# A change to a kernel

A Trainium2 kernel in raw Bass. Each change is traced through the code before it is run; then its result is given, and at the end why.

## The inputs

From the reference program:

~~~python
kernel_name = 'mk_gnn_resnorm_d1_gnn_r8_35aaa1'
_drawn_inputs = setup_inputs
def setup_inputs(seed: int=0):
    np.random.seed(seed)
    _w = jnp.asarray
    def _rec_inputs():
        import jax
        import jax.numpy as jnp
        _gk = jax.random.key(seed)
        x = -0.0005121 + 1.001 * jax.random.normal(jax.random.fold_in(_gk, 1), (6250, 64), jnp.float32)
        src = jax.random.randint(jax.random.fold_in(_gk, 2), (200000,), 0, 6250, jnp.int32)
        dst = jax.random.randint(jax.random.fold_in(_gk, 3), (200000,), 0, 6250, jnp.int32)
        _o = jnp.argsort(dst, stable=True)
        src = src[_o]
        dst = dst[_o]
        edge_attr_64 = -9.77346e-05 + 0.999888 * jax.random.normal(jax.random.fold_in(_gk, 12), (200000, 64), jnp.float32)
        return (x, src, dst, edge_attr_64)
    x, src, dst, edge_attr_64 = _rec_inputs()
    def _L0_gnn_setup():
        import jax, jax.numpy as jnp
        import numpy as np
        N_NODES = 6250
        N_EDGES = 100000
        D_EDGE = 64
        D_NODE = 64
        D_IN = 2 * D_EDGE + D_NODE
        D_HID = 256
        D_OUT = 64
        key = jax.random.key(seed)
        ks = jax.random.split(key, 6)
        node_feat = jax.random.normal(ks[0], (N_NODES, D_NODE), dtype=jnp.float32)
        edge_feat = jax.random.normal(ks[1], (N_EDGES, D_EDGE), dtype=jnp.float32)
        senders = jax.random.randint(ks[2], (N_EDGES,), 0, N_NODES, dtype=jnp.int32)
        receivers = jax.random.randint(ks[3], (N_EDGES,), 0, N_NODES, dtype=jnp.int32)
        W1 = jax.random.normal(ks[4], (D_IN, D_HID), dtype=jnp.float32) * (1.0 / np.sqrt(D_IN))
        b1 = jnp.zeros((D_HID,), dtype=jnp.float32)
        W2 = jax.random.normal(ks[5], (D_HID, D_OUT), dtype=jnp.float32) * (1.0 / np.sqrt(D_HID))
        b2 = jnp.zeros((D_OUT,), dtype=jnp.float32)
        return {'node_feat': node_feat, 'edge_feat': edge_feat, 'senders': senders, 'receivers': receivers, 'W1': W1, 'b1': b1, 'W2': W2, 'b2': b2}
    _L0_gnn_all = _L0_gnn_setup()
    _L0_gnn_in = {k: v for k, v in _L0_gnn_all.items() if k in ('W1', 'b1', 'W2', 'b2')}
    del _L0_gnn_all
    return {'x': x, 'src': src, 'dst': dst, 'edge_attr_64': edge_attr_64, 'L0_gnn_W1': _L0_gnn_in['W1'], 'L0_gnn_b1': _L0_gnn_in['b1'], 'L0_gnn_W2': _L0_gnn_in['W2'], 'L0_gnn_b2': _L0_gnn_in['b2']}
def setup_inputs(seed=0):
    import zlib
    import numpy as np
    out = dict(_drawn_inputs(seed))
    spreads = {'L0_gnn_b1': (0.0, 0.355), 'L0_gnn_b2': (0.0, 0.281)}
    factors = {}
    for name, (base, spread) in spreads.items():
        noise = np.random.default_rng([zlib.crc32(name.encode()), seed]).standard_normal(out[name].shape)
        drawn = base * np.exp(spread * noise) if base else spread * noise
        out[name] = jnp.asarray(drawn.astype(out[name].dtype))
    for name, factor in factors.items():
        out[name] = (out[name] * factor).astype(out[name].dtype)
    return out
~~~

## The kernel

This version passes the check below. Parts that the changes do not touch are left out, as marked.

~~~python
from contextlib import ExitStack
import concourse.bass as bass
from concourse import mybir
from concourse.alu_op_type import AluOpType as ALU
N_NODES = 6250
N_EDGES = 200000
D = 64
D_HID = 256
P = 128
EPS = 1e-05
COLS = 16
QUAD = 4
# ... lines 13 to 23 left out
assert N_CHUNKS % 2 == 0 and LAST_EDGES % HALF == 0 and PAD <= LAST_EDGES and 0 < LAST_PARTS < P
# ... lines 25 to 28 left out
assert TABLE_ROWS >= N_NODES + P and TABLE_ROWS % P == 0
# ... lines 30 to 33 left out
assert NT % (2 * GT) == 0
FIRST = 2
MINIS = 3
MINI = 4
SHARE = MINIS * MINI
SHARE_FROM = COLS - SHARE
SLOTS = P // 2
GROUP_NODES = 448
SLOT_GROUPS = -(-N_NODES // GROUP_NODES)
NODE_PAIRS = SLOT_GROUPS // 2
PAIR_NODES = 2 * GROUP_NODES
SLOT_COLS = SLOT_GROUPS * SLOTS
# ... lines 46 to 48 left out
SHARE_CHUNKS = N_CHUNKS - FIRST - SUMS
SHARE_PAIRS = SHARE_CHUNKS // 2
TILES = SHARE_CHUNKS * MINIS
# ... lines 52 to 59 left out
for u in range(SUMS + 1):
    lo, hi = max(a for a in SUM_AT if a <= u), min(a for a in SUM_AT if a >= u)
    SUM_FROM.append(SUM_AT[lo] + (SUM_AT[hi] - SUM_AT[lo]) * (u - lo) // max(1, hi - lo) // 2 * 2)
assert len(GROUP_ENDS) == NODE_PAIRS - 1 and SUM_FROM == sorted(SUM_FROM)
# ... lines 64 to 75 left out
BATCHES_OF_RANKS = 2
BATCH_CHUNKS = SHARE_CHUNKS // BATCHES_OF_RANKS
BATCH_TILES = BATCH_CHUNKS * MINIS
RANKS = SLOT_GROUPS * BATCH_TILES
assert SLOT_GROUPS % 2 == 0 and PAIR_NODES == SLOT_COLS and SHARE_CHUNKS % BATCHES_OF_RANKS == 0
assert FIRST % 2 == 0 and SHARE_CHUNKS % 2 == 0 and TILES % ROUND == 0 and OH_BUFS % ROUND == 0 and TILES % 2 == 0 and RANKS <= 4 * 512
assert NODE_PAIRS % 2 == 1 and SLOT_GROUPS * GROUP_NODES <= TABLE_ROWS
assert SHARE_FROM == QUAD == OUT_TABLES and COLS % OUT_TABLES == 0
CODE = 0x3000
POW = 60
def build(nc, x, src, dst, edges, w1, b1, w2, b2, consts, out):
# ... lines 87 to 92 left out
    fp16 = mybir.dt.float16
# ... lines 94 to 96 left out
    with ExitStack() as ctx:
        def sb(name, shape, dt=fp32):
            return ctx.enter_context(nc.sbuf_tensor(name, shape, dt))
        def ps(name, shape):
            return ctx.enter_context(nc.psum_tensor(name, shape, fp32))
        def sem(name):
            return ctx.enter_context(nc.semaphore(name))
        cst = sb("cst", [P, 3 * P + 4 + SLOT_COLS + NODE_PAIRS + SLOT_GROUPS])
        ident = cst[:, 0:P]
# ... lines 106 to 112 left out
        group_slot = cst[:, 3 * P + 3 + SLOT_COLS + NODE_PAIRS:3 * P + 3 + SLOT_COLS + NODE_PAIRS + SLOT_GROUPS]
        minus_limit = cst[:, 3 * P + 3 + SLOT_COLS + NODE_PAIRS + SLOT_GROUPS:]
        iota_h = sb("iota_h", [P, SLOT_COLS], fp16)
        iota_rows = sb("iota_rows", [P, HOT // HOT_ROW, HOT_ROW + 2], fp16)
        above_bf = sb("above_bf", [P, P], bf16)
        nothing = sb("nothing", [P, 6 * D], bf16)
        ones_bf = sb("ones_bf", [P, P], bf16)
        slot = sb("slot", [P, SHARE_CHUNKS + 1, SHARE])
        share_nodes = sb("share_nodes", [P, SHARE_CHUNKS + 1, SHARE, 2], bf16)
        fullest = sb("fullest", [P, 1])
        over = sb("over", [P, 2])
# ... lines 124 to 129 stand in the diff
        cols_code = [sb(f"cols_code{n}", [P, N_CHUNKS, COLS], i16) for n in range(2)]
        cols_f = [sb(f"cols_f{n}", [P, N_CHUNKS, COLS]) for n in range(2)]
        lowest = sb("lowest", [N_CHUNKS, HALVES])
        highest = sb("highest", [N_CHUNKS, HALVES])
        wide = sb("wide", [N_CHUNKS, HALVES])
        diag = sb("diag", [N_CHUNKS, HALVES, N_CHUNKS])
        base = sb("base", [P, HALVES, N_CHUNKS])
        rel = sb("rel", [P, N_CHUNKS, COLS], bf16)
        win_at = sb("win_at", [1, 1 + N_CHUNKS, HALVES], i32)
# ... lines 139 to 164 left out
        with ExitStack() as early:
# ... lines 166 to 168 left out
            share_f = sb_early("share_f", [P, MINI, TILES])
            node_i = sb_early("node_i", [P, MINI, TILES], i32)
            slot_row = sb_early("slot_row", [1, SLOT_GROUPS, BATCH_TILES], bf16)
            from_group = sb_early("from_group", [P, MINI, SLOT_GROUPS + 1, BATCH_TILES], bf16)
            in_group = sb_early("in_group", [P, MINI, SLOT_GROUPS, BATCH_TILES], bf16)
            before = sb_early("before", [P, MINI, SLOT_GROUPS, BATCH_TILES], bf16)
            counts = sb_early("counts", [P, SLOT_GROUPS, BATCH_TILES], bf16)
            with ExitStack() as first:
                rows_i = [first.enter_context(nc.sbuf_tensor("rows_i0", [N_CHUNKS, CHUNK], i32)), rows_i1]
                rows_f = [first.enter_context(nc.sbuf_tensor(f"rows_f{n}", [N_CHUNKS, CHUNK], fp32)) for n in range(2)]
# ... lines 179 to 187 stand in the diff
                return middle.enter_context(nc.sbuf_tensor(name, shape, dt))
            with ExitStack() as sharing:
                to_slot = [sharing.enter_context(nc.sbuf_tensor(f"to_slot{m}", [P, MINI, SLOT_COLS], bf16)) for m in range(MINIS)]
                slots_out = [sharing.enter_context(nc.sbuf_tensor(f"slots_out{b}", [P, NODE_PAIRS, MINIS, SLOT_W], bf16))
                             for b in range(2)]
            to_node = sb_middle("to_node", [P, OH_BUFS, HOT], bf16)
            apart = sb_middle("apart", [P, APARTS, HOT], bf16)
            slot_rel = [sb_middle(f"slot_rel{r}", [P, PART_TILES]) for r in range(RING)]
            halves_sum = [sb_middle(f"halves_sum{k}", [P, HOT]) for k in range(4)]
            used = (OH_BUFS + APARTS) * HOT // 2 + RING * PART_TILES + 4 * HOT
            sb_middle("end_sharing", [P, MINIS * MINI * SLOT_COLS // 2 + NODE_PAIRS * MINIS * SLOT_W - used])
# ... lines 199 to 208 left out
        sb("room", [P, CHUNK + 2 * MINI * TILES + (3 * MINI * RANKS + MINI * BATCH_TILES + 2 * RANKS) // 2
                    + max(3 * CHUNK, (MINI + 1) * RANKS // 2)])
        psum = ps("psum", [P, 8, 512])
        bank = [psum[:, n, :] for n in range(8)]
        ps_nodes = bank[0]
        ps_pay = bank[1]
        ps_win = [[bank[2 + b][D * h:D * (h + 1), 0:WINDOW] for h in range(HALVES)] for b in range(2)]
        ps_share = bank[4:8]
        ps_y = bank[2:4]
        ps_back = [bank[2 + b][:, 2 * P:4 * P] for b in range(2)]
        ps_hid = [bank[4 + 2 * b:6 + 2 * b] for b in range(2)]
        ps_fold = [bank[n][D:2 * D, 0:HOT] for n in (3, 2)]
        all_ranks = psum[:, 4:8, :].rearrange("p a k -> p (a k)")[:, 0:RANKS]
        s_cst = sem("s_cst")
        s_row = [sem(f"s_row{n}") for n in range(2)]
        s_w = sem("s_w")
        s_x = sem("s_x")
# ... lines 226 to 234 stand in the diff
        s_pad = sem("s_pad")
        s_pre = sem("s_pre")
        s_tp = sem("s_tp")
        s_te = sem("s_te")
        s_b = sem("s_b")
        s_f = [sem(f"s_f{n}") for n in range(2)]
        s_codes = sem("s_codes")
        s_rows_code = [sem(f"s_rows_code{n}") for n in range(2)]
        s_rows_rest = sem("s_rows_rest")
        s_over = sem("s_over")
# ... lines 245 to 291 left out
        s_o = sem("s_o")
        s_y = sem("s_y")
        s_half = sem("s_half")
        s_yT = sem("s_yT")
        s_yTs = sem("s_yTs")
        s_st = sem("s_st")
        s_ag = sem("s_ag")
        s_mv = sem("s_mv")
        s_rs = sem("s_rs")
        s_ln = sem("s_ln")
# ... lines 302 to 311 stand in the diff
            def __init__(self, n, cols=COLS, window=False, share=False, sums=False, only=0):
                self.n, self.cols, self.window, self.share, self.sums, self.only = n, cols, window, share, sums, only
                self.quads = [(QUAD * q, min(QUAD, cols - QUAD * q)) for q in range(-(-cols // QUAD))]
        EARLY = Mode(0, window=True)
        SHARING = Mode(0, SHARE_FROM, window=True, share=True)
        SUMMING = Mode(0, window=True, sums=True)
        BY_DST = Mode(1)
        SHARE_BY_SRC = Mode(0, only=SHARE_FROM)
        END_SHARE = FIRST + SHARE_CHUNKS
        SCATTERED = 16 * ((SHARE_FROM * SHARE_CHUNKS + COLS * (N_CHUNKS - SHARE_CHUNKS)) // OUT_TABLES + 1)
        assert END_SHARE % 2 == 0
# ... lines 323 to 334 left out
        def early_chunks(chunk):
            for b in range(FIRST):
                chunk(b, 0, b, EARLY, None)
        def sharing_loop(e, chunk, apart=0, between=None):
            def pair(i):
                for b in range(2):
                    chunk(2 * i + b + FIRST, i + FIRST // 2, b, SHARING, 2 * i + b)
            with e.Fori(0, SHARE_PAIRS - apart) as i:
                pair(i)
            for i in range(apart):
                between(i)
                pair(SHARE_PAIRS - apart + i)
        def is_final(c):
            return isinstance(c, int) and c == N_CHUNKS - 1
        def summing_loop(e, chunk):
            for u in range(SUMS):
                c = END_SHARE + u
                chunk(c, c // 2, c % 2, SUMMING, u)
# ... lines 353 to 359 left out
        CHUNK_ROUNDS = MINIS * ROUNDS
        BANKS = len(ps_share)
        assert CHUNK_ROUNDS == MINIS * QUADS and ROUNDS % BANKS == 0
# ... lines 363 to 395 left out
        def _(e):
# ... lines 397 to 418 left out
            def step(c, i, b, mode, at):
                if not (isinstance(c, int) and c + 2 >= N_CHUNKS):
                    e.wait_ge(s_rest, c + 3)
                    load_chunk(c + 2, b)
                if mode.share:
                    e.wait_ge(s_slot_ev, CHUNK_ROUNDS * (at + 1) + BANKS)
                    e.dma_start(slot_tab[:, :, bass.ds(at * (MINIS * SLOT_W), MINIS * SLOT_W)].rearrange("g p w -> p g w"),
                                slots_out[b][:, :, :, :].rearrange("p g m w -> p g (m w)")).then_inc(s_slot_out[b], 16)
                if mode is SUMMING:
                    for k in range(RING, PARTS * NODE_PAIRS):
                        if SUM_FROM[at] < first_tile(k - RING + 1) <= SUM_FROM[at + 1]:
                            e.wait_ge(s_tile, first_tile(k - RING + 1) + OH_BUFS)
                            load_part(k // PARTS, k % PARTS)
            for b in range(2):
                load_chunk(b, b)
            early_chunks(step)
# ... lines 435 to 443 left out
            def first_pieces(i):
                assert PART_FROM[RING] <= MINIS * 2 * (SHARE_PAIRS // 2)
# ... lines 446 to 454 left out
            sharing_loop(e, step, apart=RING * PIECES // 2, between=first_pieces)
# ... lines 456 to 461 left out
            summing_loop(e, step)
# ... lines 463 to 473 left out
            e.wait_ge(s_pre, PRE_FLAG)
# ... lines 475 to 503 left out
        def _(e):
# ... lines 505 to 514 left out
            def add_chunk(c, i, b, mode, at):
                e.wait_ge(s_tgt, c + 1)
                for t in range(mode.cols):
# ... lines 518 to 520 left out
                    if mode.window:
# ... lines 522 to 525 left out
                        e.indirect_dma_start(out_tab, at, payload[b][:, t, :], None,
                                             element_offset=k * TABLE_ROWS * D, compute_op=ALU.add).then_inc(s_tab[k], 16)
                    else:
                        e.wait_ge(s_in, 16 * (COLS * (c - N_CHUNKS) + t + 1))
                        e.nop(nofuse=True)
                        e.indirect_dma_start(in_tab if mode is BY_DST else out_tab, at, payload[b][:, t, :], None,
                                             compute_op=ALU.add).then_inc(s_in, 16)
# ... lines 533 to 538 left out
            sharing_loop(e, add_chunk)
# ... lines 540 to 543 left out
            e.wait_ge(s_pre, PRE_FLAG)
# ... lines 545 to 566 left out
        def _(e):
            e.dma_start(cst[:, :], consts).then_inc(s_cst, 16)
            e.wait_ge(s_pre, 1)
            e.sem_inc(s_ev, 2)
            def code_rows(n, q):
                code, own = quad_rows(n, q)
                e.activation(code, own, ACT.Copy, bias=float(CODE)).then_inc(s_rows_code[n], 1)
            for n in range(2):
                e.wait_ge(s_row[n], 64)
                e.activation(rows_f[n][:, :], rows_i[n][:, :], ACT.Copy).then_inc(s_f[n], 1)
                if n == 0:
                    code_rows(0, 0)
            for w, (n, a, z) in enumerate(TBATCH):
                e.wait_ge(s_tp, w + 1)
                e.activation(cols_f[n][:, :, a:z].rearrange("p c j -> p j c"),
                             bank[w % 4][:, 0:(z - a) * N_CHUNKS].rearrange("p (j c) -> p j c", c=N_CHUNKS),
                             ACT.Copy).then_inc(s_te, 1)
            def split_hi(i, c, b):
                e.wait_ge(s_feat[b], 32 * (i + 1))
                e.wait_ge(s_quad, QUADS * c + 1)
                e.activation(parts[b][:, :, 1:1 + D], feat[b][:, :, :], ACT.Copy).then_inc(s_hi, 1)
            def put_nodes(s, b):
                e.activation(parts[b][:, SHARE_FROM:COLS, 1 + 3 * D:1 + SLOT_W],
                             share_nodes[:, bass.ds(s, 1), :, :].rearrange("p a k w -> p (a k) w"),
                             ACT.Copy).then_inc(s_nodes_in, 1)
            def split_mid(c, b):
                e.wait_ge(s_rest, c + 3)
                e.activation(parts[b][:, :, 1 + D:1 + 2 * D], rest[:, :, :], ACT.Copy).then_inc(s_mid, 1)
            def slots(i, s, b, rounds):
                for r in rounds:
# ... lines 597 to 601 left out
                    e.activation(slots_out[b][:, g:g + n, m, :],
                                 ps_share[r % BANKS][:, 0:n * SLOT_W].rearrange("p (g w) -> p g w", w=SLOT_W),
                                 ACT.Copy).then_inc(s_slot_ev, 1)
            def chunk(c, i, b, mode, at, ahead=True):
# ... lines 606 to 609 left out
                for q in range(QUADS):
                    if q < len(mode.quads):
# ... lines 612 to 616 left out
                        e.activation(payload[b][:, t:t + n, :], quad[:, :, 1:D + 1], ACT.Copy)
# ... lines 618 to 625 left out
                    if mode.share:
# ... lines 627 to 629 left out
                        rounds = range(MINIS * q, MINIS * q + MINIS)
# ... lines 631 to 663 left out
            def flush(g):
# ... lines 665 to 668 left out
                for k in range(4):
                    last = e.activation(halves_sum[k][:, :], ps_share[k][:, 0:HOT], ACT.Copy)
                    if k % 2:
                        last.then_inc(s_flush, 1)
            def put_sums(g, h, c):
                e.wait_ge(s_fold, 2 * g + (h + 2))
                e.activation(aggT[D:2 * D, bass.ds(g * PAIR_NODES + GROUP_NODES * h, GROUP_NODES)], ps_fold[c % 2],
                             ACT.Copy).then_inc(s_folded, 1)
            def prologue(pair):
                split_hi(pair, 2 * pair, 0)
                split_mid(2 * pair, 0)
# ... lines 680 to 682 left out
            e.activation(share_f[:, :, :].rearrange("p k (c m) -> p k c m", m=MINIS),
                         cols_f[0][:, FIRST:END_SHARE, SHARE_FROM:COLS].rearrange("p c (m k) -> p k c m", m=MINIS),
                         ACT.Copy).then_inc(s_share_f, 1)
            split_mid(0, 0)
            early_chunks(chunk)
            for q in range(QUADS):
                code_rows(1, q)
            for n in range(BATCHES_OF_RANKS):
                for j, (a, w) in enumerate(RANK_PIECES):
# ... lines 692 to 697 stand in the diff
            summing_loop(e, chunk)
            flush(NODE_PAIRS - 1)
            e.wait_ge(s_pre, PRE_FLAG)
            again = e.value_load(flag_i[0:1, 0:1], min_val=0, max_val=1)
            with e.If(again > 0):
                prologue(PAIRS)
                with e.Fori(PAIRS, 2 * PAIRS - 1) as i:
                    for b in range(2):
                        chunk(2 * i + b, i, b, BY_DST, None)
                for b in range(2):
                    chunk(4 * PAIRS - 2 + b, 2 * PAIRS - 1, b, BY_DST, None, b == 0)
                prologue(2 * PAIRS)
                with e.Fori(2 * PAIRS, 2 * PAIRS + SHARE_PAIRS - 1) as i:
                    for b in range(2):
                        chunk(2 * i + b, i, b, SHARE_BY_SRC, None)
                for b in range(2):
                    chunk(2 * (2 * PAIRS + SHARE_PAIRS - 1) + b, 2 * PAIRS + SHARE_PAIRS - 1, b, SHARE_BY_SRC, None, b == 0)
            def out_of_transposes(g, b):
# ... lines 716 to 719 left out
                e.activation(xT[g % 3][0:rows, 0:cols], bank[b][0:rows, 0:cols], ACT.Copy).then_inc(s_cat, 1)
# ... lines 721 to 754 left out
        def _(e):
            steps = [0]
            def step(ins):
                steps[0] += 1
                ins.then_inc(s_pre, 1)
                e.wait_ge(s_pre, steps[0])
            e.memset(zeros[:, :, :], 0.0).then_inc(s_zero, 1)
            e.memset(ones[:, :], 1.0).then_inc(s_one, 1)
            e.memset(minus_half[:, :], -0.5)
            step(e.memset(win_at[:, :, :], 0))
            for s, first in ((s_wadd, 1), (s_rest, 2), (s_quad, QUADS + 1),
                             (s_tile, OH_BUFS), (s_slot, CHUNK_ROUNDS), (s_slot_ev, BANKS), (s_flush, 2), (s_fold, 1), (s_folded, 1), (s_to_node_act, 1),
                             (s_slot_out[0], 16), (s_slot_out[1], 16)):
# ... lines 768 to 773 stand in the diff
            e.tensor_copy(above_bf[:, :], above)
            e.tensor_tensor(fold_mat[:, :], ident[:, 0:D], ident[:, D:2 * D], ALU.add)
            e.memset(ones_bf[:, :], 1.0)
            e.memset(slot[:, SHARE_CHUNKS, :], -1.0)
            e.memset(share_nodes[:, SHARE_CHUNKS, :, :], 0.0)
            e.memset(nothing[:, :], 0.0)
            e.tensor_copy(slot_row[:, :, :], group_slot[0:1, :].rearrange("p (g a) -> p g a", a=1).to_broadcast(
                [1, SLOT_GROUPS, BATCH_TILES])).then_inc(s_one, 1)
            for b in range(2):
                e.tensor_copy(parts[b][:, :, 0], weight.to_broadcast([P, COLS])).then_inc(s_one, 1)
            e.tensor_scalar(spare_row[:, :], part_no, float(SPARE), None, ALU.add).then_inc(s_one, 1)
            def code_rows(q):
                code, own = quad_rows(0, q)
                e.tensor_scalar(code, own, CODE, None, ALU.add).then_inc(s_rows_rest, 1)
# ... lines 788 to 791 left out
            step(e.tensor_reduce(lowest[:, :], halves, AX.X, ALU.min))
            step(e.tensor_reduce(highest[:, :], halves, AX.X, ALU.max))
            step(e.tensor_tensor(wide[:, :], highest[:, :], lowest[:, :], ALU.subtract))
            step(e.tensor_scalar(wide[:, :], wide[:, :], WINDOW - 0.5, None, ALU.is_gt))
            for h in range(HALVES):
                last = e.tensor_scalar(diag[:, h, :], ident[0:N_CHUNKS, 0:N_CHUNKS], lowest[:, h:h + 1], None, ALU.mult)
            step(last)
# ... lines 799 to 801 left out
            step(e.tensor_scalar(cols_code[0][:, :, :], cols_f[0][:, :, :], float(CODE), None, ALU.add))
            e.wait_ge(s_b, 1)
            lows = HALVES * N_CHUNKS
            step(e.tensor_copy(base[:, :, :].rearrange("p h c -> p (h c)"), bank[7][:, 0:lows]))
            step(e.tensor_copy(win_at[:, 1:, :].rearrange("p c h -> p h c"),
                               bank[7][0:1, 0:lows].rearrange("p (h c) -> p h c", h=HALVES)))
            step(e.tensor_reduce(is_wide[:, :], bank[7][:, lows:lows + HALVES], AX.X, ALU.max))
            step(e.tensor_scalar(is_wide[:, :], is_wide[:, :], 0.5, None, ALU.is_gt))
            step(e.tensor_scalar(shift[:, :], is_wide[:, :], float(1 << 14), None, ALU.mult))
            e.wait_ge(s_te, 2 * BATCHES)
            for h in range(HALVES):
                cols = slice(HALF * h, HALF * (h + 1))
                last = e.scalar_tensor_tensor(rel[:, :, cols], cols_f[1][:, :, cols], shift[:, 0:1],
                                              base[:, h, :].rearrange("p (c k) -> p c k", k=1).to_broadcast(
                                                  [P, N_CHUNKS, HALF]), ALU.add, ALU.subtract)
            step(last)
            assert steps[0] == PRE_EARLY, steps
            def in_groups(n, groups):
                tiles = slice(BATCH_TILES * n, BATCH_TILES * (n + 1))
                for g in groups:
                    last = e.tensor_scalar(from_group[:, :, g, :], share_f[:, :, tiles], float(g * GROUP_NODES), None,
                                           ALU.is_ge)
                return last
            def ranks_ahead(c, q):
# ... lines 826 to 828 left out
                elif (c, q) == (0, 3):
                    e.memset(before[:, 0, :, :], 0.0)
                elif (c, q) == (0, 4):
                    in_groups(0, range(3, 6))
                elif (c, q) == (1, 1):
                    in_groups(0, range(6, 8))
                elif (c, q) == (1, 3):
                    e.memset(from_group[:, :, 0, :], 1.0)
                    e.memset(from_group[:, :, SLOT_GROUPS, :], 0.0)
                    in_groups(0, range(8, 11))
# ... lines 839 to 844 stand in the diff
                for k in range(MINI // 2 * n, MINI // 2 * (n + 1)):
                    e.tensor_copy(by_chunk[:, k, :, :, 0], high[:, k, :, :])
                    last = e.tensor_tensor(by_chunk[:, k, :, :, 1], both[:, k, :, :], high[:, k, :, :], ALU.subtract)
                step(last)
            def ranks():
                for n in range(BATCHES_OF_RANKS):
                    step(in_groups(n, range(11 if n == 0 else 1, SLOT_GROUPS)))
                    step(e.tensor_tensor(in_group[:, :, :, :], from_group[:, :, 0:SLOT_GROUPS, :], from_group[:, :, 1:, :],
                                         ALU.subtract))
                    for k in range(MINI - 1):
                        step(e.tensor_tensor(before[:, k + 1, :, :], before[:, k, :, :], in_group[:, k, :, :], ALU.add))
                    if n > 0:
                        e.wait_ge(s_totals, n)
                    step(e.tensor_tensor(counts[:, :, :], before[:, MINI - 1, :, :], in_group[:, MINI - 1, :, :], ALU.add))
                    assert steps[0] == PRE_GROUPS[n], (n, steps)
                    nodes_of(n)
                    if n == 1:
                        assert steps[0] == PRE_NODES, steps
                        e.wait_ge(s_totals, 2)
                        step(e.tensor_reduce(fullest[0:BATCH_TILES, :], ps_totals, AX.X, ALU.max))
                        step(e.tensor_scalar(over[0:BATCH_TILES, :], fullest[0:BATCH_TILES, :].to_broadcast([BATCH_TILES, 2]),
                                             SLOTS + 0.5, None, ALU.is_gt))
                        assert steps[0] == PRE_OVER, steps
                    e.wait_ge(s_first, len(RANK_PIECES) * (n + 1))
                    step(e.tensor_tensor(place[:, :, :, :].rearrange("p k g t -> p k (g t)"),
# ... lines 870 to 888 stand in the diff
                step(e.tensor_scalar(shift[:, :], shift[:, :], float(1 << 24), None, ALU.mult))
                step(e.tensor_scalar(pair_first, pair_first, shift[:, 0:1], None, ALU.add))
            def split_rest(c, b):
                if not isinstance(c, int) or c > 0:
                    e.wait_ge(s_lo, c)
                e.wait_ge(s_hi, c + 1)
                e.tensor_tensor(rest[:, :, :], feat[b][:, :, :], parts[b][:, :, 1:1 + D],
                                ALU.subtract).then_inc(s_rest, 1)
            def split_lo(c, b):
                e.wait_ge(s_mid, c + 1)
                e.tensor_tensor(parts[b][:, :, 1 + 2 * D:1 + 3 * D], rest[:, :, :],
                                parts[b][:, :, 1 + D:1 + 2 * D], ALU.subtract).then_inc(s_lo, 1)
            def windows(d):
                _, ats = nc.values_load_multi_w_load_instructions(
                    win_at[0:1, bass.ds(d, 1), :].rearrange("p a k -> p (a k)"), engines=[mybir.EngineType.DVE],
                    min_val=0, max_val=N_NODES)
                return ats
            def add_window(c, b, ats, h):
# ... lines 907 to 909 left out
                at = ats[h]
                e.tensor_tensor(aggT[0:D, bass.ds(at, WINDOW)], aggT[0:D, bass.ds(at, WINDOW)],
                                ps_win[1 - b][h], ALU.add).then_inc(s_wadd, 1)
# ... lines 913 to 919 left out
            def to_slots(s, m, columns):
                for k in columns:
# ... lines 922 to 924 left out
                    last = e.tensor_scalar(to_slot[m][:, k, :], iota_h[:, :],
                                           slot[:, bass.ds(s, 1), MINI * m + k:MINI * m + k + 1].rearrange("p a k -> p (a k)"),
                                           None, ALU.is_equal)
                if MINI - 1 in columns:
                    last.then_inc(s_to_slot, 1)
            def relative(g, p):
# ... lines 931 to 933 left out
                e.scalar_tensor_tensor(slot_rel[p % RING][:, 0:n], slots_in[p % RING][:, 0:n, 3 * D],
                                       pair_first[:, bass.ds(g, 1)], slots_in[p % RING][:, 0:n, 3 * D + 1],
                                       ALU.subtract, ALU.add).then_inc(s_slot_rel, 1)
# ... lines 937 to 958 left out
            def targets(c, b, d, mode):
# ... lines 960 to 963 left out
                ins = e.scalar_tensor_tensor(target[b][:, first:n], again_sign[b][:, first:n], spare_row[:, 0:1],
                                             cols_f[mode.n][:, bass.ds(d, 1), first:n].rearrange("p a j -> p (a j)"),
                                             ALU.mult, ALU.max)
# ... lines 967 to 980 left out
            def summing_chunk(c, i, b, mode, u):
# ... lines 982 to 984 left out
                ats = windows(c)
                e.wait_ge(s_quad, QUADS * c + 1)
                for q in range(QUADS):
# ... lines 988 to 992 left out
                    if q == 1:
                        for h in range(HALVES):
                            add_window(c, b, ats, h)
                    if q == QUADS - 1:
# ... lines 997 to 999 left out
                        if ahead:
                            split_lo(c + 1, 1 - b)
# ... lines 1002 to 1008 left out
                    if q == 0 and ahead:
                        split_rest(c + 1, 1 - b)
            def sharing_chunk(c, i, b, mode, s):
                ats = windows(c)
# ... lines 1013 to 1016 left out
                to_slots(s, 1, range(MINI))
                to_slots(s, 2, (0, 1))
                targets(c, b, c, mode)
                split_rest(c + 1, 1 - b)
                add_window(c, b, ats, 0)
                to_slots(s, 2, (2,))
                add_window(c, b, ats, 1)
                to_slots(s, 2, (3,))
                to_slots(s + 1, 0, (0,))
                split_lo(c + 1, 1 - b)
                to_slots(s + 1, 0, (1, 2, 3))
            def chunk(c, i, b, mode, at, d=None, ahead=True):
                if mode.share:
                    sharing_chunk(c, i, b, mode, at)
                    return
                d = c if d is None else d
                if mode.sums:
# ... lines 1034 to 1040 stand in the diff
                        same_nodes(c, b, d, mode, q)
                    if mode.window and q == 0:
                        for h in range(HALVES):
                            hot(b, d, h)
                    if ahead and q == 0:
                        split_rest(c + 1, 1 - b)
                    if mode.window and q in (1, 2):
                        add_window(c, b, ats, q - 1)
                    if ahead and q == 2:
                        split_lo(c + 1, 1 - b)
                    if mode is EARLY:
                        ranks_ahead(c, q)
                targets(c, b, d, mode)
                if mode is EARLY:
                    ranks_ahead(c, QUADS)
# ... lines 1056 to 1068 stand in the diff
                add_window(N_CHUNKS, 0, ats, h)
            again = e.value_load(flag_i[0:1, 0:1], min_val=0, max_val=1)
            with e.If(again > 0):
                e.tensor_scalar(cols_code[1][:, :, :], cols_f[1][:, :, :], float(CODE), None, ALU.add).then_inc(s_codes, 1)
                e.wait_ge(s_codes, 1)
                prologue(2 * PAIRS)
                with e.Fori(PAIRS, 2 * PAIRS - 1) as i:
                    for b in range(2):
                        chunk(2 * i + b, i, b, BY_DST, None, 2 * i + b - N_CHUNKS)
                pad(4 * PAIRS - 1)
                for b in range(2):
                    chunk(4 * PAIRS - 2 + b, 2 * PAIRS - 1, b, BY_DST, None, N_CHUNKS - 2 + b, b == 0)
                prologue(4 * PAIRS)
                with e.Fori(2 * PAIRS, 2 * PAIRS + SHARE_PAIRS - 1) as i:
                    for b in range(2):
                        chunk(2 * i + b, i, b, SHARE_BY_SRC, None, 2 * i + b - (2 * N_CHUNKS - FIRST))
                for b in range(2):
                    c = 2 * (2 * PAIRS + SHARE_PAIRS - 1) + b
                    chunk(c, 0, b, SHARE_BY_SRC, None, c - (2 * N_CHUNKS - FIRST), b == 0)
                e.wait_ge(s_wadd, HALVES * (N_CHUNKS + 1) + 2)
                with e.Fori(0, N_TILES) as i:
                    e.wait_ge(s_inT, i + 1)
                    cols = aggT[0:D, bass.ds(i * P, P)]
                    e.scalar_tensor_tensor(cols, bank[0][0:D, 0:P], is_wide[0:D, 0:1], cols, ALU.mult, ALU.add).then_inc(s_ina, 1)
# ... lines 1093 to 1096 left out
            def sum_tables(g, b):
                n = tiles_in(g)
                e.wait_ge(s_load[b], 16 * OUT_TABLES * (g // 2 + 1))
                e.tensor_tensor(tabs[b][:, 0:2, 0:n * D], tabs[b][:, 0:2, 0:n * D], tabs[b][:, 2:4, 0:n * D],
                                ALU.add).then_inc(s_half, 1)
# ... lines 1102 to 1104 left out
                e.tensor_tensor(tab_sum[b][:, 0:n * D], tabs[b][:, 0, 0:n * D], tabs[b][:, 1, 0:n * D],
                                ALU.add).then_inc(s_sum, 1)
            def add_tables(g, b):
# ... lines 1108 to 1113 left out
                for h in range(sides):
                    at = aggT[D:2 * D, g * (GT * P) + h:g * (GT * P) + n * P:sides]
                    last = e.tensor_tensor(at, at, bank[b][D * h:D * (h + 1), 2 * P:2 * P + cols], ALU.add)
                last.then_inc(s_added, 1)
            def group(g, b):
# ... lines 1119 to 1122 left out
                if g < GROUPS:
                    back = ps_back[b][:, 0:2 * P].rearrange("p (t h d) -> p h t d", h=2, d=D)
                    mine, own = (v.rearrange("p (h t) d -> p h t d", h=2) for v in (y[b], tile_cols(xs, g, n)))
                    e.tensor_tensor(mine, own, back, ALU.add).then_inc(s_y, 1)
                else:
                    e.tensor_tensor(y[b][:, 0:1, :], tile_cols(xs, g, n),
                                    ps_back[b][:, 0:D].rearrange("p (t d) -> p t d", d=D), ALU.add).then_inc(s_y, 1)
# ... lines 1130 to 1138 left out
                e.tensor_scalar(var_eps[:, 0:n], mv[:, 0:n, 1], EPS, None, ALU.add).then_inc(s_ag, 1)
# ... lines 1140 to 1144 left out
                for t in range(n):
                    last = e.tensor_scalar(tile_cols(xs, g, n)[:, t, :], y[b][:, t, :], mv[:, t, 0:1], rstd[:, t:t + 1],
                                           ALU.subtract, ALU.mult)
# ... lines 1148 to 1155 left out
        def _(e):
            for w, (n, a, z) in enumerate(TBATCH):
# ... lines 1158 to 1163 left out
                for j in range(a, z):
                    last = e.transpose(bank[w % 4][:, (j - a) * N_CHUNKS:(j - a + 1) * N_CHUNKS],
                                       rows_f[n][:, j // HALF * HALF_EDGES + j % HALF:(j // HALF + 1) * HALF_EDGES:HALF], ident[0:N_CHUNKS, 0:N_CHUNKS])
                last.then_inc(s_tp, 1)
            e.wait_ge(s_one, 6)
            e.wait_ge(s_pre, PRE_WIDE)
            lows = HALVES * N_CHUNKS
            e.matmul(bank[7][:, 0:lows], ones[0:N_CHUNKS, :], diag[:, :, :].rearrange("p h c -> p (h c)"), start=True, stop=True)
            e.matmul(bank[7][:, lows:lows + HALVES], ones[0:N_CHUNKS, :], wide[:, :], start=True, stop=True).then_inc(s_b, 1)
            e.wait_ge(s_te, 2 * BATCHES)
            e.wait_ge(s_pre, PRE_EARLY)
            def ranks():
                flat = counts[:, :, :].rearrange("p g t -> p (g t)")
# ... lines 1177 to 1183 stand in the diff
                                 stop=True).then_inc(s_ranks, 1)
                    for g in range(SLOT_GROUPS):
# ... lines 1186 to 1194 stand in the diff
                e.nop(nofuse=True)
                for j in range(HALF):
                    for k in range(3):
                        for h in range(HALVES):
                            t = HALF * h + j
                            last = e.matmul(ps_win[b][h], parts[b][:, t, 1 + k * D:1 + (k + 1) * D], onehot[b][:, t // 2, :, t % 2],
                                            start=(j == 0 and k == 0), stop=(j == HALF - 1 and k == 2))
                last.then_inc(s_quad, QUADS)
            def spread(d, q, n):
# ... lines 1204 to 1206 left out
            def slot_round(s, b, r):
# ... lines 1208 to 1211 left out
                if first == 0:
                    e.wait_ge(s_to_slot, MINIS * s + m + 1)
                for g in range(first, min(first + 2, NODE_PAIRS)):
                    o = g % 2 * SLOT_W
                    for k in range(MINI):
                        last = e.matmul(ps_share[r % BANKS][:, o:o + SLOT_W], to_slot[m][:, k, g * P:(g + 1) * P],
                                        parts[b][:, SHARE_FROM + MINI * m + k, 1:], start=(k == 0), stop=(k == MINI - 1))
# ... lines 1219 to 1254 left out
            def chunk(c, i, b, mode, at, d=None):
# ... lines 1256 to 1260 left out
                for q in range(QUADS):
# ... lines 1262 to 1282 left out
                    if mode.share:
                        for r in range(MINIS * q, MINIS * q + MINIS):
# ... lines 1285 to 1295 left out
            e.matmul(bank[3][:, 0:WINDOW], nothing[:, 0:P], nothing[:, 0:WINDOW], start=True, stop=True)
# ... lines 1297 to 1299 left out
            early_chunks(chunk)
            ranks()
            sharing_loop(e, chunk)
            summing_loop(e, chunk)
            again = e.value_load(flag_i[0:1, 0:1], min_val=0, max_val=1)
            with e.If(again > 0):
                e.wait_ge(s_codes, 1)
                e.wait_ge(s_rows_code[1], QUADS)
                with e.Fori(PAIRS, 2 * PAIRS) as i:
                    for b in range(2):
                        chunk(2 * i + b, i, b, BY_DST, None, 2 * i + b - N_CHUNKS)
                with e.Fori(2 * PAIRS, 2 * PAIRS + SHARE_PAIRS) as i:
                    for b in range(2):
                        chunk(2 * i + b, i, b, SHARE_BY_SRC, None, 2 * i + b - (2 * N_CHUNKS - FIRST))
                with e.Fori(0, N_TILES) as i:
# ... lines 1315 to 1317 left out
                    e.transpose(bank[0][0:D, 0:P], in_now[:, :], ident).then_inc(s_inT, 1)
            def x_turned(g, b):
# ... lines 1320 to 1324 left out
                for k in range(turns):
                    last = e.transpose(bank[b][0:D * sides, k:turns * P:turns],
                                       tile_cols(xs, g, n)[:, 2 * k:2 * k + sides, :].rearrange("p t d -> p (t d)"), ident)
                last.then_inc(s_xt, 1)
            def sum_turned(g, b):
# ... lines 1330 to 1333 left out
                for k in range(turns):
                    last = e.transpose(bank[b][0:D * sides, 2 * P + k:2 * P + turns * P:turns],
                                       tab_sum[b][:, P * k:P * k + D * sides], ident)
# ... lines 1337 to 1370 left out
            def back(g, b):
                e.wait_ge(s_yTs, g + 1)
                if g < GROUPS:
                    for t in range(2):
                        last = e.transpose(ps_back[b][:, P * t:P * (t + 1)], yT[b][:, P * t:P * (t + 1)], ident)
                else:
                    last = e.transpose(ps_back[b][:, 0:D], yT[b][0:D, 0:P], ident[0:D, 0:D])
# ... lines 1378 to 1410 left out
def kernel(x, src, dst, edge_attr_64, L0_gnn_W1, L0_gnn_b1, L0_gnn_W2, L0_gnn_b2):
# ... lines 1412 to 1415 left out
    consts = np.concatenate([np.eye(P, dtype=np.float32), np.tile(part.T, (P, 1)),
# ... lines 1417 to 1419 left out
                             np.tile(np.arange(SLOT_GROUPS) * SLOTS, (P, 1)),
# ... lines 1421 to 1431 left out
~~~

## The check

Each version is built for the chip and then run in the instruction-level simulator with its race detector on. The run must end, and the outputs must be finite and agree with the reference within bounds. A version can fail by a data race, a semaphore race, a deadlock, NaN or inf, wrong values, a read of memory that it has not written, or a refusal by the build. The simulator fills memory that was never written with NaN and refuses most reads of bytes that still belong to an earlier tile.

## Change 1, to the kernel above

~~~diff
--- before.py
+++ after.py
@@ -124,6 +124,7 @@
         is_wide = sb("is_wide", [P, 1])
         spare_row = sb("spare_row", [P, 1])
         ident_bf = sb("ident_bf", [P, P], bf16)
+        ident_h = sb("ident_h", [P, P], fp16)
         ones = sb("ones", [P, P])
         zeros = sb("zeros", [P, 1, TABLE_ROWS // P // ZERO_TIMES * D])
         rows_code = [sb(f"rows_code{n}", [N_CHUNKS, CHUNK], i16) for n in range(2)]
@@ -179,9 +180,6 @@
             place_flat = sb_early("place", [P, MINI, RANKS], fp16)
             place = place_flat[:, :, :].rearrange("p k (g t) -> p k g t", t=BATCH_TILES)
             first_slot = sb_early("first_slot", [P, SLOT_GROUPS, BATCH_TILES], fp16)
-            half_sum = from_group[:, :, 1:8, :].bitcast(fp16)
-            quarter_sum = from_group[:, :, 8:11, :].bitcast(fp16)
-            eighth_sum = from_group[:, :, 11:13, :].bitcast(fp16)
             node_hi_i = place_flat[:, :, 0:2 * TILES].bitcast(i32)
         with ExitStack() as middle:
             def sb_middle(name, shape, dt=fp32):
@@ -226,9 +224,12 @@
         s_xz = sem("s_xz")
         s_share_f = sem("s_share_f")
         RANK_PIECES = [(a, min(512, RANKS - a)) for a in range(0, RANKS, 512)]
+        ps_slot = [bank[4 + k][:, 0:BATCH_TILES] for k in range(MINI)]
         ps_totals = bank[2][0:BATCH_TILES, 0:2 * BATCHES_OF_RANKS * SLOT_GROUPS]
         ps_over = bank[2][:, 2 * BATCHES_OF_RANKS * SLOT_GROUPS:2 * BATCHES_OF_RANKS * SLOT_GROUPS + 2]
         s_first = sem("s_first")
+        s_placed = sem("s_placed")
+        s_slot_rows = sem("s_slot_rows")
         s_totals = sem("s_totals")
         s_one = sem("s_one")
         s_zero = sem("s_zero")
@@ -302,10 +303,11 @@
         s_out = sem("s_out")
         PRE_WIDE = 6
         PRE_EARLY = 13
-        PRE_GROUPS = (19, 34)
-        PRE_NODES = 36
-        PRE_OVER = 38
-        PRE_FLAG = 47
+        PRE_GROUPS = (19, 33)
+        PRE_NODES = 35
+        PRE_OVER = 37
+        PRE_PLACES = (23, 38)
+        PRE_FLAG = 45
         W_LOADS = 7
         block = ctx.enter_context(nc.Block())
         class Mode:
@@ -692,6 +694,11 @@
                     e.wait_ge(s_ranks, len(RANK_PIECES) * n + j + 1)
                     e.activation(first_slot[:, :, :].rearrange("p g t -> p (g t)")[:, a:a + w], all_ranks[:, a:a + w],
                                  ACT.Copy).then_inc(s_first, 1)
+                by_chunk = slot[:, BATCH_CHUNKS * n:BATCH_CHUNKS * (n + 1), :].rearrange("p c (m k) -> p k c m", m=MINIS)
+                for k in range(MINI):
+                    e.wait_ge(s_placed, MINI * n + k + 1)
+                    e.activation(by_chunk[:, k, :, :], ps_slot[k].rearrange("p (c m) -> p c m", m=MINIS),
+                                 ACT.Copy).then_inc(s_slot_rows, 1)
             e.wait_ge(s_pre, PRE_NODES)
             put_nodes(0, 0)
             sharing_loop(e, chunk)
@@ -768,6 +775,7 @@
                 e.sem_inc(s, first)
             e.wait_ge(s_cst, 16)
             e.tensor_copy(ident_bf[:, :], ident).then_inc(s_one, 1)
+            e.tensor_copy(ident_h[:, :], ident)
             e.tensor_copy(iota_twice[:, :, :], iota[:, 0:WINDOW].rearrange("p (n k) -> p n k", k=1).to_broadcast([P, WINDOW, 2]))
             e.tensor_copy(iota_h[:, :], iota_slots)
             e.tensor_copy(iota_rows[:, :, 0:HOT_ROW], iota_slots[:, 0:HOT].rearrange("p (a k) -> p a k", k=HOT_ROW))
@@ -839,6 +847,8 @@
             def nodes_of(n):
                 if n == 0:
                     step(e.tensor_copy(node_i[:, :, :], share_f[:, :, :]))
+                else:
+                    e.wait_ge(s_placed, MINI * n)
                 step(e.tensor_scalar(node_hi_i[:, :, :], node_i[:, :, :], 0x1F80, None, ALU.bitwise_and))
                 by_chunk = share_nodes[:, 0:SHARE_CHUNKS, :, :].rearrange("p c (m k) w -> p k c m w", m=MINIS)
                 high, both = (v[:, :, :].rearrange("p k (c m) -> p k c m", m=MINIS) for v in (node_hi_i, node_i))
@@ -870,19 +880,13 @@
                                          before[:, :, :, :].rearrange("p k g t -> p k (g t)"),
                                          first_slot[:, :, :].rearrange("p (a g) t -> p a (g t)", a=1).to_broadcast(
                                              [P, MINI, RANKS]), ALU.add))
-                    step(e.tensor_tensor(place[:, :, :, :], place[:, :, :, :], in_group[:, :, :, :], ALU.mult))
-                    step(e.tensor_tensor(half_sum, place[:, :, 0:7, :], place[:, :, 7:14, :], ALU.add))
-                    step(e.tensor_tensor(quarter_sum, half_sum[:, :, 0:3, :], half_sum[:, :, 3:6, :], ALU.add))
-                    e.tensor_tensor(eighth_sum[:, :, 0, :], quarter_sum[:, :, 0, :], quarter_sum[:, :, 1, :], ALU.add)
-                    step(e.tensor_tensor(eighth_sum[:, :, 1, :], quarter_sum[:, :, 2, :], half_sum[:, :, 6, :], ALU.add))
-                    by_chunk = slot[:, BATCH_CHUNKS * n:BATCH_CHUNKS * (n + 1), :].rearrange("p c (m k) -> p k c m", m=MINIS)
-                    eighths = [eighth_sum[:, :, h, :].rearrange("p k (c m) -> p k c m", m=MINIS) for h in range(2)]
+                    assert steps[0] == PRE_PLACES[n], (n, steps)
                     for k in range(MINI):
-                        last = e.tensor_tensor(by_chunk[:, k, :, :], eighths[0][:, k, :, :], eighths[1][:, k, :, :], ALU.add)
-                    step(last)
-            def flags():
+                        step(e.tensor_tensor(place[:, k, :, :], place[:, k, :, :], in_group[:, k, :, :], ALU.mult))
+            def flag_seen():
                 e.wait_ge(s_over, 1)
                 step(e.tensor_scalar(shift[:, :], ps_over[:, 0:1], 0.5, None, ALU.is_gt))
+            def flags():
                 step(e.tensor_tensor(shift[:, :], shift[:, :], is_wide[:, :], ALU.max))
                 step(e.tensor_copy(flag_i[:, :], shift[:, :]))
                 assert steps[0] == PRE_FLAG, steps
@@ -1034,7 +1038,7 @@
                     summing_chunk(c, i, b, mode, at)
                     return
                 if mode.window:
-                    ats = windows(c)
+                    ats = ahead_windows.pop() if ahead_windows else windows(c)
                     e.wait_ge(s_quad, QUADS * c + 1)
                 for q in range(QUADS):
                     if q < len(mode.quads):
@@ -1056,13 +1060,19 @@
             def prologue(c):
                 split_rest(c, 0)
                 split_lo(c, 0)
-            prologue(0)
+            ahead_windows = []
+            split_rest(0, 0)
+            ahead_windows.append(windows(0))
+            split_lo(0, 0)
             early_chunks(chunk)
             ranks()
             e.memset(xs[96:P, NT, :], 0.0).then_inc(s_xz, 1)
+            flag_seen()
+            e.wait_ge(s_slot_rows, MINI)
             to_slots(0, 0, range(MINI))
+            e.wait_ge(s_slot_rows, MINI * BATCHES_OF_RANKS)
+            sharing_loop(e, chunk)
             flags()
-            sharing_loop(e, chunk)
             summing_loop(e, chunk)
             ats = windows(N_CHUNKS)
             for h in range(HALVES):
@@ -1177,7 +1187,9 @@
                 first_slots = slot_row[:, :, :].rearrange("p g t -> p (g t)")
                 for n in range(BATCHES_OF_RANKS):
                     e.wait_ge(s_pre, PRE_GROUPS[n])
-                    e.wait_ge(s_first, len(RANK_PIECES) * n)
+                    if n > 0:
+                        e.wait_ge(s_first, len(RANK_PIECES) * n)
+                        e.wait_ge(s_slot_rows, MINI * n)
                     for j, (a, w) in enumerate(RANK_PIECES):
                         e.matmul(bank[4 + j][:, 0:w], above_bf[:, :], flat[:, a:a + w], start=True, stop=False)
                         e.matmul(bank[4 + j][:, 0:w], ones_bf[0:1, :], first_slots[:, a:a + w], start=False,
@@ -1186,9 +1198,17 @@
                         k = 2 * (SLOT_GROUPS * n + g)
                         last = e.matmul(ps_totals[:, k:k + 2], counts[:, g, :], ones_bf[:, 0:2], start=True, stop=True)
                     last.then_inc(s_totals, 1)
-                e.wait_ge(s_pre, PRE_OVER)
-                e.matmul(ps_over, ones[0:BATCH_TILES, :], over[0:BATCH_TILES, :], start=True, stop=True).then_inc(s_over, 1)
+                    if n == BATCHES_OF_RANKS - 1:
+                        e.wait_ge(s_pre, PRE_OVER)
+                        e.matmul(ps_over, ones[0:BATCH_TILES, :], over[0:BATCH_TILES, :], start=True, stop=True).then_inc(s_over, 1)
+                    for k in range(MINI):
+                        e.wait_ge(s_pre, PRE_PLACES[n] + k + 1)
+                        for g in range(SLOT_GROUPS):
+                            last = e.matmul(ps_slot[k], ident_h[:, :], place[:, k, g, :], start=(g == 0),
+                                            stop=(g == SLOT_GROUPS - 1))
+                        last.then_inc(s_placed, 1)
                 e.wait_ge(s_first, len(RANK_PIECES) * BATCHES_OF_RANKS)
+                e.wait_ge(s_slot_rows, MINI * BATCHES_OF_RANKS)
             def sum_windows(c, b):
                 e.wait_ge(s_hot, HALVES * (c + 1))
                 e.wait_ge(s_wadd, HALVES * c + 2)
~~~

### Trace

1. The hunks, in order.
- New SBUF `ident_h` [P, P] fp16.
- Views `half_sum`, `quarter_sum`, `eighth_sum` of `from_group` removed.
- `ps_slot[k]` = `bank[4 + k][:, 0:BATCH_TILES]`, banks 4 to 7; new `s_placed`, `s_slot_rows`.
- New `PRE_*` constants, with `PRE_PLACES = (23, 38)` and `PRE_FLAG = 45`.
- ScalarE copies `ps_slot[k]` into `slot`, waits `s_placed`, increments `s_slot_rows`.
- VectorE fills `ident_h`.
- `nodes_of(1)` waits `s_placed`.
- The add tree is replaced by four stepped multiplies; `flags` is split into `flag_seen` and `flags`.
- `chunk` takes `ats` from `ahead_windows` when present.
- `windows(0)` is loaded early; two `s_slot_rows` waits; `flags()` moves behind `sharing_loop`.
- TensorE `ranks`: waits on `s_first`, `s_slot_rows` for n > 0.
- TensorE: `ps_over` matmul inside n = 1, 14-matmul groups into `ps_slot[k]`, final wait on `s_slot_rows`.

2. Do the `s_pre` counts agree? From 13: `in_groups` 14, `in_group` 15, three `before` 18, `counts` 19. `nodes_of(0)` gives 20, 21, 22; the `place` add is 23; four multiplies 24 to 27. Batch 1 reaches 33 at `counts`, 35 after `nodes_of(1)`, 37 after `over`, 38 at the add, 42 after the multiplies. `flag_seen` is 43, `flags` 44 and 45. Every assert holds. The old count confirms the method: 23 plus five steps is 28, plus six is 34.

3. Shapes. SLOT_GROUPS = 14, so RANKS = 14 × BATCH_TILES ≤ 2048 and BATCH_TILES ≤ 146, within one bank. `by_chunk[:, k]` is [P, BATCH_CHUNKS, 3], matching `ps_slot[k]` split by `m=MINIS`. Both matmul operands are fp16 in SBUF with fp32 output in PSUM. `ident_h` adds 256 bytes a partition; the total cannot be formed from the printed lines.

4. Values. After masking, each element has one non-zero group. The largest first slot is 13 × 64 = 832 plus a rank of at most 512, an integer that fp16 holds exactly below 2048. The identity matmul sums 14 terms in fp32. Each `k` has its own bank, with `start=(g == 0)` once, so no group clears another's bits.

5. Is `ident_h` ordered before TensorE reads it? Its copy carries no increment. Later VectorE instructions increment `s_one` and `s_pre`, TensorE waits `s_one >= 6` and then `s_pre >= 24`, and several `step` waits lie between. `above_bf` rests on the same chain. The copy follows `wait_ge(s_cst, 16)`.

6. Banks 4 to 7. TensorE writes `ps_slot[k]` of batch n after `s_pre >= PRE_PLACES[n] + k + 1`. That step follows VectorE's `wait_ge(s_first, len(RANK_PIECES) * (n + 1))`, so ScalarE has finished with `all_ranks`. ScalarE reads bank 4 + k after `s_placed >= 4n + k + 1`, while TensorE writes another bank. Batch 1's rank matmuls wait `s_slot_rows >= 4`, and the slot rounds follow the wait for 8. These banks are closed on both sides.

7. `place`, `in_group`, `first_slot`. `node_hi_i` aliases `place_flat`; `nodes_of(1)` waits `s_placed >= 4`, which the last matmul of batch 0 raises, and the batch 1 add comes later still. The Trainium skill, page "PSUM — Partial Sum Buffer", states that matmuls complete in program order. ScalarE rewrites `first_slot` after `s_ranks`, which follows `s_pre >= 33`, past the add at 23. The sharing buffers that reuse early space are written after `s_slot_rows >= 8`, except `to_slot[0]`, written at 4; its overlap with `place` depends on addresses that are not printed. It is 7168 bytes at the start of the freed space, where the earlier early tiles come first.

8. Deadlock in `ranks`? VectorE at 33 needs `s_totals >= 1`, given before TensorE's place matmuls. `s_placed >= 4` needs `s_pre >= 27`. TensorE batch 1 needs 33 and `s_slot_rows >= 4`, which ScalarE gives after `s_placed`. `s_first` for batch 1 needs only `s_ranks`. TensorE waits 37, then 39 to 42, none of which needs TensorE past that point. ScalarE's `PRE_NODES` wait is already met. No cycle.

9. Does moving `flags()` starve a `PRE_FLAG` wait? The printed waits, on SP at line 474, GpSimd at 544 and ScalarE after `flush`, all stand behind those engines' sharing loops. `s_pre` reaches 45 before VectorE's `summing_loop`. Lines 435 to 443, 446 to 454 and 456 to 461 are left out.

10. Bank 2. `ps_over` is now read by `flag_seen` before the loop, after `s_over >= 1`. TensorE next writes bank 2 in the sharing loop as `ps_win[0]`. Its exit wait `s_slot_rows >= 8` implies only step 42, and step 43 is issued beside the k = 3 matmuls, which target bank 7. Is the window write ordered after the read? `sum_windows` waits `s_hot >= HALVES * (c + 1)` and `s_wadd >= HALVES * c + 2`. For c = 2, `add_window(c, ...)` adds chunk c − 1; with the preset 1 and two increments a chunk, chunks 0 and 1 give 5, and the wait asks 6. The sixth comes from VectorE's first `sharing_chunk`, after step 43 has completed. Other uses of bank 2 in lines 1256 to 1295 are not printed.

11. `slot` reads. `to_slots(0, 0)` reads chunk 0, batch 0, behind `s_slot_rows >= 4`; the loop follows the wait for 8. Both waits name counts from a single incrementing engine.

12. `shift` across the loop. It holds the `over` flag from step 43; `flags` reads it afterwards, and no printed line in `sharing_chunk` writes it. `pair_first` is adjusted in `flags`, ahead of `relative` in the summing phase. `flag_i` is written at 45, before VectorE's own `value_load`. TensorE's `value_load` has no printed `PRE_FLAG` wait, but it follows TensorE's `summing_loop`, whose `sum_windows` waits on `s_wadd` values raised by VectorE after `flags`.

13. `windows(0)` early. `win_at[:, 0]` was set by a stepped memset, and the load comes after step 13. The list is popped by chunk 0, an EARLY chunk with a window, outside any `Fori`; chunk 1 falls back to `windows(c)`. Summing and sharing chunks return before that line. `split_lo(0, 0)` keeps its `s_mid` wait.

14. Forecast. Counts, banks and aliases close on printed lines, and no fault was followed to a failure. The riskiest new access is the TensorE read of `place` against the `node_hi_i` write, closed by `e.wait_ge(s_placed, MINI * n)`; next is bank 2 after `flag_seen`, closed by the `s_wadd` wait. The version is expected to pass.

Verdict before the run: it passes the check (chance of passing: 70 in 100).

### Result

The version passed the check. It also gave the right result on a Trainium2 chip.

## Why change 1 passed

A near version failed with a data race:

~~~text
PsumBankConflict: PSUM bank conflict (core 0): Activation READ(psum) and the earlier PE WRITE(psum) both use PSUM bank 1, partitions 0-31, and nothing orders them: the earlier instruction is PE instruction #286 and engine Activation is only synchronized with PE instructions through #272.
Prior Instruction I-11363 :  PE Matmult out=[dt.float32@psum_set+629:[[4096, 128], [1, 117]]] in=[dt.float16@place_set+3159:[[6552, 128], [1, 117]], dt.float16@ident_h_set:[[128, 128], [1, 128]]] start_tensor_calc=False stop_tensor_calc=True tile_size=(128, 128) tile_position=(0, 0)  update:S[s_placed]++1
[cut]
~~~

From that version to this one:

~~~diff
--- before.py
+++ after.py
@@ -225,5 +225,5 @@
         s_share_f = sem("s_share_f")
         RANK_PIECES = [(a, min(512, RANKS - a)) for a in range(0, RANKS, 512)]
-        ps_slot = bank[1][:, 0:MINI * BATCH_TILES].rearrange("p (k t) -> p k t", k=MINI)
+        ps_slot = [bank[4 + k][:, 0:BATCH_TILES] for k in range(MINI)]
         ps_totals = bank[2][0:BATCH_TILES, 0:2 * BATCHES_OF_RANKS * SLOT_GROUPS]
         ps_over = bank[2][:, 2 * BATCHES_OF_RANKS * SLOT_GROUPS:2 * BATCHES_OF_RANKS * SLOT_GROUPS + 2]
@@ -698,5 +698,5 @@
                 for k in range(MINI):
                     e.wait_ge(s_placed, MINI * n + k + 1)
-                    e.activation(by_chunk[:, k, :, :], ps_slot[:, k, :].rearrange("p (c m) -> p c m", m=MINIS),
+                    e.activation(by_chunk[:, k, :, :], ps_slot[k].rearrange("p (c m) -> p c m", m=MINIS),
                                  ACT.Copy).then_inc(s_slot_rows, 1)
             e.wait_ge(s_pre, PRE_NODES)
@@ -1188,5 +1188,7 @@
                 for n in range(BATCHES_OF_RANKS):
                     e.wait_ge(s_pre, PRE_GROUPS[n])
-                    e.wait_ge(s_first, len(RANK_PIECES) * n)
+                    if n > 0:
+                        e.wait_ge(s_first, len(RANK_PIECES) * n)
+                        e.wait_ge(s_slot_rows, MINI * n)
                     for j, (a, w) in enumerate(RANK_PIECES):
                         e.matmul(bank[4 + j][:, 0:w], above_bf[:, :], flat[:, a:a + w], start=True, stop=False)
@@ -1202,7 +1204,6 @@
                     for k in range(MINI):
                         e.wait_ge(s_pre, PRE_PLACES[n] + k + 1)
-                        e.wait_ge(s_slot_rows, max(1, MINI * (n - 1) + k + 1)) if n else None
                         for g in range(SLOT_GROUPS):
-                            last = e.matmul(ps_slot[:, k, :], ident_h[:, :], place[:, k, g, :], start=(g == 0),
+                            last = e.matmul(ps_slot[k], ident_h[:, :], place[:, k, g, :], start=(g == 0),
                                             stop=(g == SLOT_GROUPS - 1))
                         last.then_inc(s_placed, 1)
~~~

The change could most easily have broken where ScalarE copies sum k out of PSUM while TensorE builds sum k + 1. `e.wait_ge(s_placed, MINI * n + k + 1)` orders the copy behind group k only; TensorE goes on to group k + 1 without waiting for that copy.

The rule is in the Trainium skill, page "PSUM — Partial Sum Buffer": two engines on one bank and 32-partition quadrant at once collide, even at disjoint columns. The message applies the same rule.

The near version kept all four sums in `bank[1][:, 0:MINI * BATCH_TILES]`. Its message names a ScalarE read and a TensorE write of bank 1, the write being a closing `s_placed` matmul of 117 columns. It is instruction #286, while ScalarE is synchronized through #272. The difference is 14, one group of `SLOT_GROUPS` matmuls, so the read is likely the copy of the group just before.

`ps_slot = [bank[4 + k][:, 0:BATCH_TILES] for k in range(MINI)]` gives each group its own bank. The `s_placed` wait is the same in both versions; the separate banks make it sufficient. Banks 4 to 7 also hold the rank matmuls, so batch 1 must not start them before the copies end: `e.wait_ge(s_slot_rows, MINI * n)` orders that. A version with these banks and without that wait was not run.

The trace in hindsight. Step 6 decided it: "ScalarE reads bank 4 + k ... while TensorE writes another bank", with the `s_slot_rows >= 4` wait before batch 1.

Step 10 miscounts: "chunks 0 and 1 give 5, and the wait asks 6". VectorE's later `e.wait_ge(s_wadd, HALVES * (N_CHUNKS + 1) + 2)` follows only `HALVES * (N_CHUNKS + 1)` printed `add_window` increments, so the preset 1 must be joined by one more increment in left-out lines. The two early chunks then bring the count to 2 + 4 = 6 before step 43, so the `s_wadd` wait does not order the window write after the read, and step 14 repeats the error. The `s_hot` wait, which for chunk 2 asks for masks that VectorE makes in its first sharing chunk, after step 43, is likely what does; the lines of `hot` are left out.

Steps 7 (`to_slot[0]` against `place`), 9, 10 and 12 rested on left-out lines or a guessed layout; the race detector found nothing there.

To carry over. When a sum moves to TensorE and is evacuated group by group with one semaphore count per group, check which PSUM bank the next group writes while the current one is read; disjoint columns of one bank still collide. Where the groups take banks already in use, check that the next writer of those banks waits for the last copy.
